# Edges stage of the graph layer: spacing work on the Pool queue between the gathers of table rows, with an SBUF tensor for it

A Trainium2 kernel in raw Bass, reviewed for correctness before it was run.

## The reference

~~~python
import numpy as np
import jax
import jax.numpy as jnp
def _softmax(x, axis=-1):
    return jax.nn.softmax(x, axis=axis)
def _gelu(x):
    return jax.nn.gelu(x, approximate=True)
def _silu(x):
    return jax.nn.silu(x)
def _sigmoid(x):
    return jax.nn.sigmoid(x)
def _layernorm(x, axis=-1, eps=1e-05):
    m = jnp.mean(x, axis=axis, keepdims=True)
    v = jnp.var(x, axis=axis, keepdims=True)
    return (x - m) / jnp.sqrt(v + eps)
def _scatter_add(tgt, idx, src, axis=0):
    return tgt.at[idx].add(src)
def _segment_sum(src, seg, n):
    return jax.ops.segment_sum(src, seg, n)
kernel_name = 'mk_gnn_ffn_d1_gnn_r8_e819bc'
def setup_inputs(seed: int=0):
    np.random.seed(seed)
    _w = jnp.asarray
    def _rec_inputs():
        import jax
        import jax.numpy as jnp
        _gk = jax.random.key(seed)
        x = -0.0002117 + 1 * jax.random.normal(jax.random.fold_in(_gk, 1), (12500, 256), jnp.float32)
        src = jax.random.randint(jax.random.fold_in(_gk, 2), (200000,), 0, 12500, jnp.int32)
        dst = jnp.minimum((12500 * jax.random.uniform(jax.random.fold_in(_gk, 3), (200000,)) ** 2.0).astype(jnp.int32), 99999)
        _o = jnp.argsort(dst, stable=True)
        src = src[_o]
        dst = dst[_o]
        return (x, src, dst)
    x, src, dst = _rec_inputs()
    def _L0_gnn_setup():
        import jax, jax.numpy as jnp
        import numpy as np
        N = 12500
        E = 200000
        D = 256
        BN_EPS = 1e-05
        key = jax.random.key(seed)
        ks = jax.random.split(key, 6)
        node_feats = jax.random.normal(ks[0], (N, D), dtype=jnp.float32)
        src = jax.random.randint(ks[1], (E,), 0, N, dtype=jnp.int64)
        dst = jax.random.randint(ks[2], (E,), 0, N, dtype=jnp.int64)
        eps = jnp.zeros((1,), dtype=jnp.float32)
        W1 = jax.random.normal(ks[3], (D, 2 * D), dtype=jnp.float32) * (1.0 / np.sqrt(D))
        b1 = jnp.zeros((2 * D,), dtype=jnp.float32)
        W2 = jax.random.normal(ks[4], (2 * D, D), dtype=jnp.float32) * (1.0 / np.sqrt(2 * D))
        b2 = jnp.zeros((D,), dtype=jnp.float32)
        gamma = jnp.ones((D,), dtype=jnp.float32)
        beta = jnp.zeros((D,), dtype=jnp.float32)
        return {'node_feats': node_feats, 'src': src, 'dst': dst, 'eps': eps, 'W1': W1, 'b1': b1, 'W2': W2, 'b2': b2, 'gamma': gamma, 'beta': beta}
    _L0_gnn_all = _L0_gnn_setup()
    _L0_gnn_in = {k: v for k, v in _L0_gnn_all.items() if k in ('eps', 'W1', 'b1', 'W2', 'b2', 'gamma', 'beta')}
    del _L0_gnn_all
    def _L0_ffn_setup():
        import math
        import jax, jax.numpy as jnp
        import numpy as np
        CAPACITY_FACTOR = 1.25
        key = jax.random.key(seed)
        ks = jax.random.split(key, 5)
        B, L, D, F, E = (8, 1024, 256, 1024, 8)
        h = jax.random.normal(ks[0], (B, L, D), dtype=jnp.float32)
        gate_w = jax.random.normal(ks[1], (D, E), dtype=jnp.float32) * 0.02
        gate_b = jnp.zeros((E,), dtype=jnp.float32)
        w1 = jax.random.normal(ks[2], (E, D, F), dtype=jnp.float32) * (1.0 / math.sqrt(D))
        b1 = jnp.zeros((E, F), dtype=jnp.float32)
        w2 = jax.random.normal(ks[3], (E, F, D), dtype=jnp.float32) * (1.0 / math.sqrt(F))
        b2 = jnp.zeros((E, D), dtype=jnp.float32)
        return {'h': h, 'gate_w': gate_w, 'gate_b': gate_b, 'w1': w1, 'b1': b1, 'w2': w2, 'b2': b2}
    _L0_ffn_all = _L0_ffn_setup()
    _L0_ffn_in = {k: v for k, v in _L0_ffn_all.items() if k in ('gate_w', 'gate_b', 'w1', 'b1', 'w2', 'b2')}
    del _L0_ffn_all
    return {'x': x, 'src': src, 'dst': dst, 'L0_gnn_eps': _L0_gnn_in['eps'], 'L0_gnn_W1': _L0_gnn_in['W1'], 'L0_gnn_b1': _L0_gnn_in['b1'], 'L0_gnn_W2': _L0_gnn_in['W2'], 'L0_gnn_b2': _L0_gnn_in['b2'], 'L0_gnn_gamma': _L0_gnn_in['gamma'], 'L0_gnn_beta': _L0_gnn_in['beta'], 'L0_ffn_gate_w': _L0_ffn_in['gate_w'], 'L0_ffn_gate_b': _L0_ffn_in['gate_b'], 'L0_ffn_w1': _L0_ffn_in['w1'], 'L0_ffn_b1': _L0_ffn_in['b1'], 'L0_ffn_w2': _L0_ffn_in['w2'], 'L0_ffn_b2': _L0_ffn_in['b2']}
def reference(x, src, dst, L0_gnn_eps, L0_gnn_W1, L0_gnn_b1, L0_gnn_W2, L0_gnn_b2, L0_gnn_gamma, L0_gnn_beta, L0_ffn_gate_w, L0_ffn_gate_b, L0_ffn_w1, L0_ffn_b1, L0_ffn_w2, L0_ffn_b2):
    import jax
    import jax.numpy as jnp
    def _L0_gnn_ref(node_feats, src, dst, eps, W1, b1, W2, b2, gamma, beta):
        import jax, jax.numpy as jnp
        import numpy as np
        N = 12500
        E = 200000
        D = 256
        BN_EPS = 1e-05
        n = node_feats.shape[0]
        neigh = jax.ops.segment_sum(node_feats[src], dst, num_segments=n)
        h = (1.0 + eps) * node_feats + neigh
        h = jax.nn.relu(h @ W1 + b1) @ W2 + b2
        mean = jnp.mean(h, axis=0)
        var = jnp.mean(jnp.square(h - mean), axis=0)
        h = (h - mean) * jax.lax.rsqrt(var + BN_EPS) * gamma + beta
        return h
    def _L0_ffn_ref(h, gate_w, gate_b, w1, b1, w2, b2):
        import math
        import jax, jax.numpy as jnp
        import numpy as np
        CAPACITY_FACTOR = 1.25
        B, L, D = h.shape
        E = gate_w.shape[1]
        T = B * L
        C = max(1, math.ceil(CAPACITY_FACTOR * T / E))
        x = h.reshape(T, D)
        logits = x @ gate_w + gate_b
        probs = jax.nn.softmax(logits, axis=-1)
        idx = jnp.argmax(probs, axis=-1)
        prb = jnp.take_along_axis(probs, idx[:, None], axis=1)[:, 0]
        one_hot = jax.nn.one_hot(idx, E, dtype=jnp.float32)
        pos = (jnp.cumsum(one_hot, axis=0) * one_hot).sum(-1).astype(jnp.int32) - 1
        kept = pos < C
        pos_safe = jnp.where(kept, pos, C)
        buf = jnp.zeros((E, C, D), dtype=h.dtype).at[idx, pos_safe].set(x, mode='drop')
        hmid = jax.nn.relu(jnp.einsum('ecd,edf->ecf', buf, w1) + b1[:, None, :])
        ybuf = jnp.einsum('ecf,efd->ecd', hmid, w2) + b2[:, None, :]
        pos_g = jnp.minimum(pos, C - 1)
        y_tok = ybuf[idx, pos_g] * (prb * kept)[:, None]
        y = y_tok.reshape(B, L, D)
        y = jnp.nan_to_num(y, nan=0.0, posinf=10000.0, neginf=-10000.0)
        return y
    x = x + _L0_gnn_ref(_layernorm(x, axis=-1), src, dst, L0_gnn_eps, L0_gnn_W1, L0_gnn_b1, L0_gnn_W2, L0_gnn_b2, L0_gnn_gamma, L0_gnn_beta)
    x = x + _L0_ffn_ref(_layernorm(x, axis=-1)[None], L0_ffn_gate_w, L0_ffn_gate_b, L0_ffn_w1, L0_ffn_b1, L0_ffn_w2, L0_ffn_b2)[0]
    return x
_drawn_inputs = setup_inputs
def setup_inputs(seed=0):
    import zlib
    import numpy as np
    out = dict(_drawn_inputs(seed))
    spreads = {'L0_gnn_b1': (0.0, 0.408),
     'L0_gnn_b2': (0.0, 0.8),
     'L0_gnn_gamma': (1.0, 0.2),
     'L0_gnn_beta': (0.0, 0.1),
     'L0_ffn_gate_b': (0.0, 0.1),
     'L0_ffn_b1': (0.0, 0.8),
     'L0_ffn_b2': (0.0, 0.613)}
    factors = {}
    for name, (base, spread) in spreads.items():
        noise = np.random.default_rng([zlib.crc32(name.encode()), seed]).standard_normal(out[name].shape)
        drawn = base * np.exp(spread * noise) if base else spread * noise
        out[name] = jnp.asarray(drawn.astype(out[name].dtype))
    for name, factor in factors.items():
        out[name] = (out[name] * factor).astype(out[name].dtype)
    return out
~~~

## The kernel before

This version passed the check below.

Parts that the change does not touch are left out, as marked.

~~~python
import itertools
import math
from contextlib import ExitStack
from dataclasses import dataclass
import numpy as np
import concourse.bass as bass
from concourse import mybir
ALU = mybir.AluOpType
ACT = mybir.ActivationFunctionType
AX = mybir.AxisListType
RMAX = bass.bass_isa.ReduceOp.max
F32 = mybir.dt.float32
F16 = mybir.dt.float16
I32 = mybir.dt.int32
P = 128
N = 12500
D = 256
NE = 200000
NX = 8
F = 1024
CAP = -(-5 * N // (4 * NX))
DK = D // P
H1 = 2 * D
H1C = H1 // P
FC = F // P
QT = 4
QN = QT * P
NQ = -(-N // QN)
NB = NQ * QT
ET = -(-NE // P)
EFULL = NE // P
ETAIL = NE - EFULL * P
GT = 8
RG = 3
UNIT_TILES = ((24, 24, 24, 24, 16, 16, 16), (14, 14, 12, 12, 12), (12,) * 4, (10,) * 4, (11, 11, 10))
GROUPS = ((96, 4), (168, 2), (328, 1))
NU = len(UNIT_TILES)
TW = 5
FIRST = tuple(sum(sum(tiles) for tiles in UNIT_TILES[:u]) for u in range(NU + 1))
HT = FIRST[NU]
PHASES = []
GROUP_OF = []
# ... lines 43 to 48 left out
HG = _group
SINGLE = 40 * RG
NG = -(-(ET - HT) // GT)
NIT = -(-NG // RG)
EP = HT + NG * GT
PT = 4
NP = EP // PT
PAD_DST = NB * P - QN + 255
HI = 98
KEY = HI * TW
OH = KEY + P
CW = P + 8
XK = 4
SLOTS = QN * -(-CAP // QN)
SG = SLOTS // QN
ROW = D + 12
R5 = 5
X_SCALE, W_SCALE, MID_SCALE = 2.0 ** 10, 2.0 ** 8, 2.0 ** 4
EPS = 1e-5
SKIP = float(1 << 24)
assert NQ % R5 == 0 and D == 2 * P and PAD_DST >= N
assert EP % PT == 0 and HT % PT == 0 and HI * P >= N and KEY <= 2 * D
MIX = 4
PIECES = 2
TILES, MIXED = {}, {}
# ... lines 74 to 82 left out
SPREAD = {n + 1: u for n, (u, i) in MIXED.items() if i == MIX - 1}
AT = {2: (9, 2), 3: (13, 1), 4: (16, 1), 5: (19, 1), 6: (21, 2), 7: (24, 0), 8: (26, 1), 9: (28, 2), 10: (30, 2),
      11: (32, 2), 12: (34, 1), 13: (36, 0), 14: (38, 0), 15: (39, 2), 16: (41, 0), 17: (42, 2), 0: (43, 1),
      18: (44, 1), 19: (45, 2), 1: (46, 1), 20: (47, 0), 21: (48, 1), 22: (49, 2), 23: (51, 0)}
ORDER = sorted(AT, key=lambda q: AT[q]) + [NQ - 1]
# ... lines 88 to 91 left out
HOT_END = QN * 2
BOUNDS = []
# ... lines 94 to 97 left out
CONSTS = 6 + len(BOUNDS)
IDLE = NB - 2 + P * P
# ... lines 100 to 124 left out
def kernel_program(nc, x, src, dst, src_tail, dst_tail, eps, W1, b1, W2, b2, gamma, beta, gate_w, gate_b,
                   w1, xb1, w2, xb2, out):
    table = nc.dram_tensor("table", (P, NB, 2 * D), F16, kind="Internal").ap()
    rows_of = nc.dram_tensor("rows_of", (P, EP), I32, kind="Internal").ap()
    targets = nc.dram_tensor("targets", (P, EP), I32, kind="Internal").ap()
    buf = nc.dram_tensor("slot_rows", (NX * SLOTS, ROW), F32, kind="Internal").ap()
    with ExitStack() as whole:
        def keep(name, shape, dt):
            return whole.enter_context(nc.sbuf_tensor(name, shape, dt))
# ... lines 134 to 140 left out
        with ExitStack() as gnn:
            def hold(name, shape, dt):
                return gnn.enter_context(nc.sbuf_tensor(name, shape, dt))
# ... lines 144 to 147 left out
            with ExitStack() as edges:
                def lend(name, shape, dt):
                    return edges.enter_context(nc.sbuf_tensor(name, shape, dt))
# ... lines 151 to 217 left out
class Norm:
    sync: object
    gpsimd: object
    scalar: object
    vector: object
# ... lines 223 to 230 left out
def stage_norm(nc, signals, x, src, dst, src_tail, dst_tail, eps, b1, b2, gamma, beta, table, rows_of, targets,
               ident, epsc, nodes, plan, halves, w1f, w2f, W1s, W2s, b1s, b2s, gam, bet):
    with ExitStack() as ctx:
        def sb(name, shape, dt):
            return ctx.enter_context(nc.sbuf_tensor(name, shape, dt))
        def sem(name):
            return signals.enter_context(nc.semaphore(name))
# ... lines 238 to 264 left out
        WRONGS = (HT - 1, HG, HT - 16, NG, NU, 1, SINGLE)
# ... lines 266 to 321 left out
        def norm_gpsimd(pool):
            nc.gpsimd.memset(src_all[:, EFULL:EP], 0).then_inc(s_pad, 1)
            nc.gpsimd.memset(dsti[:, EFULL:EP], PAD_DST).then_inc(s_pad, 1)
            nc.gpsimd.memset(epsl[:, :], EPS / X_SCALE**2).then_inc(s_epsc, 1)
            nc.gpsimd.memset(epsc[:, :], EPS).then_inc(s_const, 1)
            nc.gpsimd.memset(ident[:, :], 0.0).then_inc(s_id, 1)
            for a, b, least in BOUNDS:
                nc.gpsimd.memset(bound[:, a:b], float(least)).then_inc(s_const, 1)
            nc.gpsimd.iota(place[:, :], pattern=[[0, 1]], base=0, channel_multiplier=1,
                           allow_small_or_imprecise_dtypes=True).then_inc(s_const, 1)
            nc.gpsimd.iota(plan.base[:, :], pattern=[[P, NB]], base=0, channel_multiplier=0,
                           allow_small_or_imprecise_dtypes=True).then_inc(s_const, 1)
            nc.gpsimd.iota(plan.iota[:, :], pattern=[[1, KEY]], base=0, channel_multiplier=0,
                           allow_small_or_imprecise_dtypes=True).then_inc(s_const, 1)
            for half in range(2):
                nc.gpsimd.iota(plan.ring[:, half * P:(half + 1) * P], pattern=[[1, P]], base=0,
                               channel_multiplier=0, allow_small_or_imprecise_dtypes=True).then_inc(s_const, 1)
            pool.wait_ge(s_id, 1)
            nc.gpsimd.affine_select(out=ident[:, :], in_=ident[:, :], compare_op=ALU.not_equal, fill=1.0,
                                    base=0, pattern=[[-1, P]], channel_multiplier=1).then_inc(s_id, 1)
            pool.wait_ge(s_ends, 1)
            nc.gpsimd.partition_all_reduce(most[:, :], ends[:, :], P, RMAX).then_inc(s_most, 1)
            pool.wait_ge(s_self, 1)
            pool.wait_ge(s_id, 2)
# ... lines 346 to 368 left out
        def norm_vector(dve):
# ... lines 370 to 403 left out
            HOTS = 2 * NP
# ... lines 405 to 427 left out
                then(nc.vector.scalar_tensor_tensor(out=kone, in0=high, scalar=float(TW), in1=ends[:, hot_to],
                                                    op0=ALU.mult, op1=ALU.add))
            def windows():
                dve.wait_ge(s_most, 1)
                dve.wait_ge(s_const, CONSTS)
                hot_max = most[:, hot_to]
                then(nc.vector.tensor_scalar(hot_min, most[:, hot_from], -1.0, None, ALU.mult))
                for t0, n, g, g0 in PHASES:
                    also(nc.vector.tensor_copy(gmin[:, g0:g0 + n // g], hot_min[:, t0:t0 + n:g]))
                also(nc.vector.tensor_tensor(block8[:, :, :], cold8(0), cold8(1), ALU.max))
                also(nc.vector.tensor_tensor(wrong[0], hot_max[:, 0:HT - 1], hot_min[:, 1:HT], ALU.subtract))
                for t0, n, g, g0 in PHASES:
                    also(nc.vector.scalar_tensor_tensor(
                        out=wrong[1][:, g0:g0 + n // g], in0=hot_max[:, t0 + g - 1:t0 + n:g], scalar=-float(TW - 1),
                        in1=hot_min[:, t0:t0 + n:g], op0=ALU.add, op1=ALU.subtract))
                also(nc.vector.scalar_tensor_tensor(out=wrong[2], in0=hot_max[:, 0:HT - 16], scalar=1.0,
                                                    in1=hot_min[:, 16:HT], op0=ALU.add, op1=ALU.subtract))
                for u in range(NU):
                    also(nc.vector.scalar_tensor_tensor(
                        out=wrong[4][:, u:u + 1], in0=hot_max[:, FIRST[u + 1] - 1:FIRST[u + 1]],
                        scalar=-float(P - 1), in1=hot_min[:, FIRST[u]:FIRST[u] + 1], op0=ALU.add,
                        op1=ALU.subtract))
                also(nc.vector.tensor_scalar(wrong[5], hot_max[:, HT - 1:HT], float(HOT_END - 1), None, ALU.subtract))
                dve.wait_ge(s_rng, link[0])
                also(nc.vector.scalar_tensor_tensor(out=wrong[6], in0=block8[:, 1, 0:SINGLE], scalar=-float(P - 4),
                                                    in1=block8[:, 0, 0:SINGLE], op0=ALU.add, op1=ALU.add))
                then(nc.vector.tensor_tensor(wrong[3], block8[:, 0, :], bound, ALU.add))
                then(nc.vector.tensor_reduce(worst[:, :], ends[:, 0:sum(WRONGS)], AX.X, ALU.max))
                then(nc.vector.tensor_scalar(ok[:, :], worst[:, :], 0.0, None, ALU.is_le))
                also(nc.vector.tensor_scalar(okm1[:, :], ok[:, :], 1.0, None, ALU.subtract))
                then(nc.vector.tensor_scalar(plan.general[:, :], ok[:, :], -float(NP), float(NP), ALU.mult, ALU.add))
            def cold8(half):
                return most[:, 0:2 * NP].rearrange("p (a g) -> p a g", a=2)[:, :, HT // PT + half:NP:2]
            def words():
                also(nc.vector.tensor_scalar(block[:, 0, :], most[:, 0:NP], -1.0, None, ALU.mult))
                also(nc.vector.tensor_copy(block[:, 1, :], most[:, NP:2 * NP]))
                also(nc.vector.tensor_scalar(blocki[:, 0, :], block8[:, 0, :], -1.0, None, ALU.mult))
                then(nc.vector.tensor_copy(gmini, gmin))
                also(nc.vector.tensor_scalar(block[:, :, :], block[:, :, :], 7, None, ALU.arith_shift_right))
                then(nc.vector.tensor_scalar(blocki[:, 0, :], blocki[:, 0, :], 2, 2, ALU.arith_shift_right,
                                             ALU.logical_shift_left))
                also(nc.vector.tensor_scalar(block[:, 1, :], block[:, 1, :], 1.0, 128.0, ALU.add, ALU.mult))
                also(nc.vector.tensor_copy(plan.least[:, :], blocki[:, 0, :]))
                also(nc.vector.tensor_scalar(blocki[:, 1, :], blocki[:, 0, :], P - 1, None, ALU.bitwise_and))
                then(nc.vector.tensor_scalar(gmini, gmini, P - 1, None, ALU.bitwise_and))
                also(nc.vector.tensor_tensor(ranges_of, block[:, 0, :], block[:, 1, :], ALU.add))
                also(nc.vector.tensor_scalar(plan.cols[:, :], gmini, ok[:, 0:1], None, ALU.mult))
                also(nc.vector.tensor_scalar(plan.above[:, :], blocki[:, 1, :], place[:, 0:1], 1.0 / X_SCALE, ALU.is_le,
                                             ALU.mult))
                then(nc.vector.tensor_tensor(spani, block8[:, 1, :], plan.least[:, :], ALU.subtract))
                also(nc.vector.tensor_scalar(plan.below[:, :], plan.above[:, :], -1.0, 1.0 / X_SCALE, ALU.mult,
                                             ALU.add))
                also(nc.vector.tensor_scalar(spani, spani, 7, None, ALU.arith_shift_right))
                then(nc.vector.tensor_scalar(blocki[:, 0, :], blocki[:, 0, :], 7, None, ALU.arith_shift_right))
                then(nc.vector.tensor_scalar(spani, spani, 1.0, float(P), ALU.add, ALU.mult))
                also(nc.vector.tensor_scalar(blocki[:, 1, :], blocki[:, 1, :], -1.0, float(P), ALU.mult, ALU.add))
                dve.wait_ge(s_rng, link[0])
                then(nc.vector.tensor_scalar(blocki[:, 1, :], blocki[:, 1, :], P - 1, None, ALU.bitwise_and))
                then(nc.vector.tensor_tensor(spans, spani, blocki[:, 1, :], ALU.add))
                then(nc.vector.scalar_tensor_tensor(out=spans, in0=spans, scalar=float(P), in1=blocki[:, 0, :],
                                                    op0=ALU.mult, op1=ALU.add))
                then(nc.vector.tensor_scalar(spans, spans, float(IDLE), None, ALU.subtract))
                also(nc.vector.tensor_scalar(plan.words[:, :], spans, ok[:, 0:1], float(IDLE), ALU.mult, ALU.add))
                for u in range(NU):
                    also(nc.vector.tensor_scalar(first[:, u:u + 1], hot_min[:, FIRST[u]:FIRST[u] + 1],
                                                 ok[:, 0:1], None, ALU.mult))
                dve.wait_ge(s_rng, link[0])
                then(nc.vector.tensor_copy(plan.unit[:, :], first[:, :]))
                then(nc.vector.tensor_scalar(turnf[:, :], plan.unit[:, :], P - 1, None, ALU.bitwise_and))
                then(nc.vector.tensor_scalar(plan.upper[:, :], turnf[:, :], place[:, 0:1], 1.0 / X_SCALE, ALU.is_le,
                                             ALU.mult))
                also(nc.vector.tensor_scalar(plan.lower[:, :], plan.upper[:, :], -1.0, 1.0 / X_SCALE, ALU.mult,
                                             ALU.add))
            def columns():
                for t0, n, g, g0 in PHASES:
                    for i in range(g):
                        also(nc.vector.tensor_tensor(kone[:, t0 + i:t0 + n:g], kone[:, t0 + i:t0 + n:g],
                                                     gmin[:, g0:g0 + n // g], ALU.subtract))
                dve.wait_ge(s_rng, link[0])
                also(nc.vector.tensor_scalar(plan.key[:, :], kone, ok[:, 0:1], okm1[:, 0:1], ALU.mult, ALU.add))
                also(nc.vector.tensor_scalar(plan.cold[:, :], plan.cold[:, :], ok[:, 0:1], okm1[:, 0:1], ALU.mult,
                                             ALU.add))
            def ranges(q, j, rnd):
                if not isinstance(q, int):
                    return
                if q == 3:
                    extremes()
                if q == 4:
                    sources()
            walk(dve, [(stat, 0), (norm, 1), (low, 2), (ranges, 0)], NQ, R5)
            windows()
            words()
            columns()
            dve.wait_ge(s_rng, link[0])
            dve.sem_inc(s_plan, 1)
        return Norm(norm_sync, norm_gpsimd, norm_scalar, norm_vector, s_tab, s_kept, s_lo, s_self, s_plan, s_id)
def stage_edges(nc, norm, halves, table, rows_of, targets, buf, ident, nodes, plan, stats, w1f, w2f, W1, W2, W1s, W2s, b1s,
                b2s):
    with ExitStack() as ctx:
        def sb(name, shape, dt):
            return ctx.enter_context(nc.sbuf_tensor(name, shape, dt))
        def psum(name, shape, dt):
            return ctx.enter_context(nc.psum_tensor(name, shape, dt))
        def sem(name):
            return ctx.enter_context(nc.semaphore(name))
        OR = 6
        BANKS = 4
        LAST = P * -(-(N - (NQ - 1) * QN) // P)
        ZR = 2
        ZEROS = NX * SLOTS // (P * ZR)
        COUNT_ZEROS = -(-HI * CW // (2 * ZR * ROW))
        OWN = 17
        part = flat32(w1f).bitcast(F16)[:, 0:2 * XK * 2 * D].rearrange("p (r k d) -> p r k d", r=2, k=XK)
        tall = flat32(w2f).bitcast(F16)[:, 0:OR * OH].rearrange("p (r c) -> p r c", r=OR)
        ranges_of = flat32(w1f).bitcast(I32)[:, EP:EP + NP]
        counts = plan.counts
        got = halves.lend(F16, RG, GT, 2 * D)
        idx = halves.lend(I32, RG, GT)
        zero = halves.lend(F32, ZR * ROW)
        ends = list(itertools.accumulate((0, NX, NB, P // 2, P // 2)))
        assert ends[-1] <= ZR * ROW
        fixed = Fixed(zero[:, ends[0]:ends[1]], zero[:, ends[1]:ends[2]], zero[:, ends[2]:ends[3]].bitcast(F16),
                      zero[:, ends[3]:ends[4]].bitcast(F16))
        hot = halves.lend(F16, 2, GT, P)
        hT = sb("e_hT", [P, DK, QN], F32)
        some_rows = flat32(hT).bitcast(F16).rearrange("p (t d) -> p t d", t=PT)
        hrow = hT[:, :, :].rearrange("p k (t d) -> p (k t) d", d=D)
        mid = sb("e_mid", [P, H1C, QN], F32)
        rel = sb("e_rel", [P, 2, GT], F32)
        some = sb("e_some", [P, 2, PT], I32)
        somef = sb("e_somef", [P, PT], F32)
        sums = psum("e_sums", [P, 2, 2 * D], F32)
        tally = psum("e_tally", [P, BANKS, 2 * D], F32)
        product = tally[:, BANKS - 1, :]
        up = psum("e_up", [P, 2, QN], F32)
        s_ones = sem("e_ones")
        s_w = sem("e_w")
        s_own, s_own2, s_init = sem("e_own"), sem("e_own2"), sem("e_init")
        s_free, s_zero, s_zeroed = sem("e_free"), sem("e_zero_s"), sem("e_zeroed")
        s_idx = [sem(f"e_idx{r}") for r in range(RG)]
        s_got = [sem(f"e_got{r}") for r in range(RG)]
        s_hot, s_rel, s_sum, s_add, s_flush = sem("e_hot_s"), sem("e_rel_s"), sem("e_sum"), sem("e_add"), sem("e_flush")
        s_hrow, s_turn, s_hT, s_up, s_mid, s_down, s_h2 = (
            sem("e_hrow_s"), sem("e_turn"), sem("e_hT_s"), sem("e_up_s"), sem("e_mid_s"), sem("e_down_s"),
            sem("e_h2"))
        s_tall, s_tile, s_count, s_fold, s_blank = (
            sem("e_tall_s"), sem("e_tile"), sem("e_count"), sem("e_fold"), sem("e_blank"))
        s_part, s_used = [sem(f"e_part{h}") for h in range(2)], sem("e_used")
        s_spread, s_cleared = sem("e_spread"), sem("e_cleared")
        s_pin, s_pgot, s_phot, s_psum, s_padd, s_pfree, s_prel = (
            sem("e_pin"), sem("e_pgot"), sem("e_phot"), sem("e_psum"), sem("e_padd"), sem("e_pfree"), sem("e_prel"))
        blocks_of = nodes[:, :, :].rearrange("p q (t d) -> p (q t) d", d=D)
        def block_no(number):
            return at(nc.s_assert_within(number, 0, NB - 1, skip_runtime_bounds_check_because="stage_norm makes it"))
        def group_no(number):
            return at(nc.s_assert_within(number, 0, NG - 1, skip_runtime_bounds_check_because="an iteration's group"))
        def ring_at(shift):
            return bass.ds(nc.s_assert_within(shift, 0, P - 1, skip_runtime_bounds_check_because="a remainder"), P)
        def general_rounds(engine):
            return engine.value_load(plan.general[0:1, 0:1], min_val=0, max_val=NP)
        def block_range(engine, word):
            return engine.snap(word % 128), engine.snap(word // 128)
        def quads_at(n, r):
            return [q for q in ORDER[:-1] if AT[q] == (n, r)]
        def tiles_at(n, r):
            tiles = TILES.get(n, ())
            parts = (0, 0, 1, 2) if n in SPREAD or n == 0 else (0, 1, 2, 3)
            return tiles[len(tiles) * parts[r] // parts[RG]:len(tiles) * parts[r + 1] // parts[RG]]
        def piece_number(u, i, r, c):
            return u * (MIX * RG * PIECES + 1) + (i * RG + r) * PIECES + c
        def piece_columns(number):
            c = number % (MIX * RG * PIECES + 1)
            return c * XK, min(XK, HI - c * XK)
        def pieces_at(n, r):
            if n not in MIXED:
                return []
            u, i = MIXED[n]
            last = i == MIX - 1 and r == RG - 1
            return [piece_number(u, i, r, c) for c in range(PIECES + last)]
        with nc.Block() as block:
            @block.sync
            def _(sp):
                norm.sync(sp)
                def indices(n, r):
                    first = n * (RG * GT) + (HT + r * GT)
                    sp.dma_start(idx[:, r, :], rows_of[:, bass.ds(first, GT)]).then_inc(s_idx[r], 16)
                for r in range(RG):
                    indices(0, r)
                sp.wait_ge(norm.s_plan, 1)
                with sp.If(general_rounds(sp) > 0):
                    with sp.Fori(0, general_rounds(sp)) as g:
                        sp.wait_ge(s_pfree, g + 1)
                        sp.dma_start(some[:, 0, :], rows_of[:, at(g, PT)]).then_inc(s_pin, 16)
                        sp.dma_start(some[:, 1, :], targets[:, at(g, PT)]).then_inc(s_pin, 16)
                def next_indices(n, r):
                    sp.wait_ge(s_got[r], n * (16 * GT) + 16 * GT)
                    indices(n + 1, r)
                def clear(n):
                    sp.dma_start(buf[at(n, P * ZR), :].rearrange("(p r) d -> p (r d)", p=P), zero[:, :]).then_inc(s_zeroed, 16)
                def piece(number):
                    k, width = piece_columns(number)
                    sp.wait_ge(s_used, number + 1)
                    sp.dma_start(part[:, number % 2, 0:width, :], table[:, k:k + width, :]).then_inc(s_part[number % 2], 16)
                sp.wait_ge(s_zero, 1)
                for n in range(NIT):
                    for r in range(RG):
                        for number in pieces_at(n, r):
                            piece(number)
                        if (n + 1) * RG + r < NG:
                            next_indices(n, r)
                    if n < ZEROS // 2:
                        clear(n * 2)
                        clear(n * 2 + 1)
                sp.wait_ge(s_zeroed, 16 * ZEROS)
            @block.gpsimd
            def _(pool):
                norm.gpsimd(pool)
                pool.wait_ge(norm.s_kept, 32)
                nc.gpsimd.memset(zero[:, :], 0.0).then_inc(s_zero, 1)
                def gather(r):
                    for t in range(GT):
                        pool.indirect_dma_start(
                            got[:, r, t, :], None, table.rearrange("p h d -> (p h) d"),
                            bass.IndirectOffsetOnAxis(ap=idx[:, r, t:t + 1], axis=0)).then_inc(s_got[r], 16)
                for r in range(RG):
                    pool.wait_ge(s_idx[r], 16)
                    gather(r)
                pinned = counter(pool, "pinned", 32)
                pool.wait_ge(norm.s_plan, 1)
                with pool.If(general_rounds(pool) > 0):
                    with pool.Fori(0, general_rounds(pool)):
                        pool.wait_ge(s_pin, pinned)
                        pool.reg_add(pinned, pinned, 32)
                        for t in range(PT):
                            pool.indirect_dma_start(
                                some_rows[:, t, :], None, table.rearrange("p h d -> (p h) d"),
                                bass.IndirectOffsetOnAxis(ap=some[:, 0, t:t + 1], axis=0)).then_inc(s_pgot, 16)
                    pool.wait_ge(s_zero, 1)
                done = counter(pool, "done", 2)
                free = counter(pool, "free", 1)
                have = counter(pool, "have", 32)
                with pool.Fori(0, SINGLE // RG):
                    for r in range(RG):
                        pool.wait_ge(s_idx[r], have)
                        pool.wait_ge(s_sum, done)
                        pool.reg_add(done, done, 1)
                        gather(r)
                    pool.reg_add(have, have, 16)
                with pool.Fori(0, NG // RG - SINGLE // RG - 1):
                    for r in range(RG):
                        pool.wait_ge(s_idx[r], have)
                        pool.wait_ge(s_free, free)
                        pool.reg_add(free, free, 1)
                        gather(r)
                    pool.reg_add(have, have, 16)
                for r in range(NG % RG):
                    pool.wait_ge(s_idx[r], 16 * (NG // RG) + 16)
                    pool.wait_ge(s_free, NG - NG % RG + r + 1 - RG - SINGLE)
                    gather(r)
                pool.wait_ge(s_zeroed, 16 * ZEROS)
                pool.wait_ge(s_blank, NU * COUNT_ZEROS)
                nc.gpsimd.memset(fixed.ones[:, :], 1.0).then_inc(s_ones, 1)
                nc.gpsimd.iota(fixed.rev[:, :], pattern=[[-1, NX]], base=NX, channel_multiplier=0,
                               allow_small_or_imprecise_dtypes=True)
                nc.gpsimd.iota(fixed.node1[:, :], pattern=[[P, NB]], base=1, channel_multiplier=1,
                               allow_small_or_imprecise_dtypes=True)
                pool.wait_ge(s_ones, 1)
                nc.gpsimd.affine_select(out=fixed.tri[:, :], in_=fixed.ones[:, :], compare_op=ALU.is_ge, fill=0.0,
                                        base=0, pattern=[[1, P]], channel_multiplier=-1)
            @block.tensor
            def _(pe):
                turn = counter(pe, "turn", 1)
                pe.sem_inc(s_pfree, 1)
                pe.wait_ge(s_init, 1)
                pe.wait_ge(norm.s_plan, 1)
                pe.wait_ge(norm.s_id, 2)
                with pe.If(general_rounds(pe) > 0):
                    with pe.Fori(0, general_rounds(pe)) as g:
                        first, end_ = block_range(pe, pe.value_load(ranges_of[0:1, at(g)], min_val=0, max_val=1 << 14))
                        pe.wait_ge(s_pgot, g * (16 * PT) + 16 * PT)
                        with pe.Fori(first, end_):
                            pe.wait_ge(s_phot, turn)
                            pe.wait_ge(s_padd, turn)
                            pe.reg_add(turn, turn, 1)
                            for t in range(PT):
                                for half in range(2):
                                    ins = nc.tensor.matmul(sums[:, 0, 0:D], hot[:, 0, t, :],
                                                           some_rows[:, t, half * D:(half + 1) * D],
                                                           start=(t == 0 and half == 0), stop=(t == PT - 1 and half == 1))
                            ins.then_inc(s_psum, 1)
                        pe.wait_ge(s_psum, pe.snap(pe.snap(turn) - 1))
                        pe.sem_inc(s_pfree, 1)
                    pe.reg_mov(turn, 1)
                pe.sem_inc(s_tile, OR)
                pe.sem_inc(s_used, 2)
                left = pe.alloc_register("left")
                def gathered_once(number):
                    r, place = number % RG, (number + 1) % 2
                    pe.wait_ge(s_got[r], (number // RG + 1) * (16 * GT))
                    pe.wait_ge(s_hot, number + 1)
                    pe.wait_ge(s_add, number + 1)
                    for t in range(GT):
                        for half in range(2):
                            ins = nc.tensor.matmul(sums[:, place, 0:D], hot[:, place, t, :],
                                                   got[:, r, t, half * D:(half + 1) * D],
                                                   start=(t == 0 and half == 0), stop=(t == GT - 1 and half == 1))
                    ins.then_inc(s_sum, 1)
                def gathered(n, r):
                    word = pe.value_load(plan.words[0:1, at(n * RG + r)], min_val=0, max_val=1 << 21)
                    windows = pe.snap(word // (P * P))
                    pe.wait_ge(s_got[r], n * (16 * GT) + 16 * GT)
                    pe.reg_add(left, windows, 0)
                    with pe.Fori(0, left):
                        place = pe.snap(turn) % 2
                        pe.wait_ge(s_hot, turn)
                        pe.wait_ge(s_add, turn)
                        pe.reg_add(turn, turn, 1)
                        for t in range(GT):
                            for half in range(2):
                                ins = nc.tensor.matmul(sums[:, place, 0:D], hot[:, place, t, :],
                                                       got[:, r, t, half * D:(half + 1) * D],
                                                       start=(t == 0 and half == 0), stop=(t == GT - 1 and half == 1))
                        ins.then_inc(s_sum, 1)
                    pe.wait_ge(s_sum, turn)
                    pe.sem_inc(s_free, 1)
                def count(t):
                    group = GROUP_OF[t]
                    pe.wait_ge(s_tall, t + 1)
                    nc.tensor.matmul(tally[:, group % BANKS, 0:KEY], tall[:, t % OR, KEY:OH], tall[:, t % OR, 0:KEY],
                                     start=(t == GROUP_OF.index(group)), stop=(group not in GROUP_OF[t + 1:])
                                     ).then_inc(s_tile, 1)
                def piece(number):
                    k0, width = piece_columns(number)
                    if k0 == 0:
                        pe.wait_ge(s_fold, number // (MIX * RG * PIECES + 1) + 1)
                    pe.wait_ge(s_part[number % 2], 16 * (number // 2 + 1))
                    for k in range(width):
                        ins = nc.tensor.matmul(product, counts[:, k0 + k, 0:P], part[:, number % 2, k, :],
                                               start=(k0 + k == 0), stop=(k0 + k == HI - 1))
                    ins.then_inc(s_used, 1)
                def quad(q, width=QN):
                    k = ORDER.index(q)
                    if k > 0:
                        pe.wait_ge(s_h2, k * DK)
                    pe.wait_ge(s_hrow, k + 1)
                    for c in range(DK):
                        for t in range(QT):
                            ins = nc.tensor.transpose(up[:, c, t * P:(t + 1) * P],
                                                      hrow[:, t, c * P:(c + 1) * P], ident[:, :])
                    ins.then_inc(s_turn, 1)
                    pe.wait_ge(s_hT, k + 1)
                    for c in range(H1C):
                        if c >= 2:
                            pe.wait_ge(s_mid, k * H1C + (c - 1))
                        for j in range(DK):
# ... lines 783 to 1013 left out
class Route:
    sync: object
    gpsimd: object
    tensor: object
    scalar: object
# ... lines 1019 to 1029 left out
def stage_route(nc, signals, x, gate_w, gate_b, buf, out, ident, epsc, nodes, stats, gam, bet, w1, xb1, w2, w1f, w2f,
                b1f, halves, fixed):
    with ExitStack() as ctx:
        def sb(name, shape, dt):
            return ctx.enter_context(nc.sbuf_tensor(name, shape, dt))
        def psum(name, shape, dt):
            return ctx.enter_context(nc.psum_tensor(name, shape, dt))
        def sem(name):
            return signals.enter_context(nc.semaphore(name))
# ... lines 1039 to 1112 left out
        def route_gpsimd(pool):
            nc.gpsimd.memset(row[:, :, :, D + 3:D + 4], 0.0).then_inc(s_rows, 1)
            nc.gpsimd.memset(seen[:, :, :, :], 0.0).then_inc(s_const, 1)
            bound = pool.to_reg(NX * SLOTS - 1)
            def scatter(q, j):
# ... lines 1118 to 1208 left out
        def route_vector(dve):
# ... lines 1210 to 1256 left out
            PICK, PLACE = 6, 5
# ... lines 1258 to 1347 left out
def stage_experts(nc, route, buf, w1, xb1, w2, xb2, out, ident, w1f, w2f, b1f, halves):
    with ExitStack() as ctx:
        def sb(name, shape, dt):
            return ctx.enter_context(nc.sbuf_tensor(name, shape, dt))
        def psum(name, shape, dt):
            return ctx.enter_context(nc.psum_tensor(name, shape, dt))
        def sem(name):
            return ctx.enter_context(nc.semaphore(name))
        NS = NX * SG
        R8 = 2 * SG
        RR = 4
        RW = R8
        MB = 4
# ... lines 1361 to 1414 left out
        with nc.Block() as block:
            @block.sync
            def _(sp):
# ... lines 1418 to 1438 left out
                walk(sp, [(load, 0), (weights, 3)], NS, R8)
            @block.gpsimd
            def _(pool):
                route.gpsimd(pool)
                ready = counter(pool, "x_ready", R8 + 1 - 3)
                take, branch = tile_counts(pool)
# ... lines 1445 to 1447 left out
                def low_hidden(s, j, rnd):
                    def work():
                        if not (isinstance(s, int) and s < 2):
                            pool.wait_ge(s_down, s - 1)
                        for c in range(FC):
                            pool.wait_ge(s_mid, s * FC + c + 1)
                            nc.gpsimd.tensor_tensor(midl[:, j % 2, c, :], midf[:, c % MB, :], midh[:, j % 2, c, :],
                                                    ALU.subtract).then_inc(s_mlo, 1)
                    def skip():
# ... lines 1457 to 1471 left out
                pool.wait_ge(s_row[0], 16)
                nc.gpsimd.memset(res[0:16, 0, 0, :], 0.0).then_inc(s_still, 1)
                nc.gpsimd.memset(nowhere[:, :], N + 1).then_inc(s_still, 1)
                pool.wait_ge(s_still, 2)
                pool.indirect_dma_start(out, bass.IndirectOffsetOnAxis(ap=nowhere[:, :], axis=0), res[0:16, 0, 0, :], None,
# ... lines 1477 to 1664 left out
def kernel(x, src, dst, L0_gnn_eps, L0_gnn_W1, L0_gnn_b1, L0_gnn_W2, L0_gnn_b2, L0_gnn_gamma, L0_gnn_beta,
# ... lines 1666 to 1681 left out
    for name, a in arrays.items():
        a = np.ascontiguousarray(a)
        ins[f"in_{name}"] = a
        aps[name] = nc.dram_tensor(f"in_{name}", a.shape, mybir.dt.from_np(a.dtype), kind="ExternalInput").ap()
    out = nc.dram_tensor("out", (N, D), F32, kind="ExternalOutput").ap()
# ... lines 1687 to 1689 left out
~~~

## The change

Each gather of `GT` tiles issues eight indirect DMAs back to back from the Pool queue. The change puts a short Pool instruction after each of them, a memset of a private `[P, 96]` fp32 tensor, so that descriptor generation is spaced out. Nothing reads that tensor, so the gathered rows, the semaphore counts and the results are meant to stay as they were.

~~~diff
--- before.py
+++ after.py
@@ -554,8 +554,9 @@
         hrow = hT[:, :, :].rearrange("p k (t d) -> p (k t) d", d=D)
         mid = sb("e_mid", [P, H1C, QN], F32)
         rel = sb("e_rel", [P, 2, GT], F32)
         some = sb("e_some", [P, 2, PT], I32)
+        between = sb("e_between", [P, 96], F32)
         somef = sb("e_somef", [P, PT], F32)
         sums = psum("e_sums", [P, 2, 2 * D], F32)
         tally = psum("e_tally", [P, BANKS, 2 * D], F32)
         product = tally[:, BANKS - 1, :]
@@ -648,8 +649,9 @@
                     for t in range(GT):
                         pool.indirect_dma_start(
                             got[:, r, t, :], None, table.rearrange("p h d -> (p h) d"),
                             bass.IndirectOffsetOnAxis(ap=idx[:, r, t:t + 1], axis=0)).then_inc(s_got[r], 16)
+                        nc.gpsimd.memset(between[:, :], 0.0)
                 for r in range(RG):
                     pool.wait_ge(s_idx[r], 16)
                     gather(r)
                 pinned = counter(pool, "pinned", 32)
~~~

## The check

The check is the build for the chip, then a run in the instruction-level simulator with its race detector on. The run must end, and the outputs must be finite and agree with the reference within bounds. The ways it can end:

A. it passes
B. a data race: two accesses to the same memory (SBUF, PSUM or DRAM) that nothing orders, a PSUM bank conflict among them
C. a semaphore race: a wait that different increments can meet, or an increment or clear that is not ordered with a wait and can change what the wait sees
D. deadlock or hang: instructions wait on each other for ever, whether the build finds the cycle, the simulator stops, or the run times out
E. NaN or inf turns up in an output or on the way
F. wrong values: finite, but they differ from the reference by more than the check allows
G. a read of memory that was never written or still holds another tile's data, or an access out of bounds
H. the build refuses the kernel: no space, an operand or instruction that the hardware rules do not allow, or a check of the builder such as low-precision accumulation
I. the chip stops the program with an error

## The review, before the run

**Semaphores.** The memset carries no `then_inc`. `s_got[r]` still rises by 16 for each of `GT` = 8 DMAs, 128 per gather. This matches `pe.wait_ge(s_got[r], n * (16 * GT) + 16 * GT)` and the SP wait in `next_indices`. The counters `done`, `free` and `have` are untouched. No wait gains or loses an increment, so no deadlock and no semaphore race follows.

**Values and operands.** Nothing reads `between`, so it brings no uninitialised read and no numeric change. A Pool memset of fp32 in SBUF is legal. The PSUM layout is unchanged. With `NG` = 155 the code adds 155 × 8 = 1240 short memsets, too few to time out.

**Space.** The tensor costs 384 bytes per partition. The visible `e_` tensors were 4096 + 8192 + 64 + 32 + 16 = 12400 bytes and become 12784. If the norm temporaries at the same stack level are larger, the peak does not move. The other allocations are left out, so a refusal cannot be excluded.

**End of the stage.** The final `iota` and `affine_select` on Pool also lack increments and are used by the next stage. The end of the Block therefore already orders such instructions before the memory is reused.

**Memory under `between`.** This place deserves the least trust. `stage_norm` allocates through `ctx.enter_context(nc.sbuf_tensor(...))` and returns `Norm(...)` inside that `with`. Its tensors are therefore freed when it returns.

`stage_edges` then allocates its `e_` tensors from the same stack level. Yet the norm code runs inside the edges Block, through `norm.sync(sp)`, `norm.gpsimd(pool)` and the like. So the `e_` tensors probably overlay norm temporaries that are still in use at run time.

The old Pool code respects this. Its early gathers write only `got`, with indices from `idx`, and both come from `halves.lend`. Its first write to an `e_` tensor is `some_rows`, an alias of `hT`, after `pool.wait_ge(norm.s_plan, 1)`. SP likewise waits for `s_plan` before it fills `some`.

The new memset breaks the pattern. The first three `gather(r)` calls stand before Pool's wait on `s_plan`, so 24 memsets of `between` run with `s_kept` and `s_idx` behind them but not `s_plan`. DVE signals `s_plan` only after `windows()`, `words()` and `columns()`. Those read and write `ends`, `most`, `block8`, `block`, `first`, `turnf` and `ok`.

Pool itself signals `s_most`, which starts that tail. SP issues the first `indices` before its own wait on `s_plan`. No visible edge orders the tail before the early memsets.

`between` sits about 12384 bytes into the `e_` region. `ends` spans at least 2·NP + 2·HT = 784 + 656 = 1440 fp32, which is 5760 bytes. `most` is the same size, and `block8` and `block` add more than 4 KB. If these are norm `sb` tensors, their region reaches past 12768 bytes.

The allocation order is hidden. If a table staging ring lies at that offset, its DMAs must already be complete before the gathers, and the overlay would be harmless.

**Repeated writes of `between`.** Eight unsynchronised memsets per gather write the same bytes. The Trainium skill's GPSIMD Engine Reference says that consecutive Pool instructions are no barrier between cores, but also that each core serves its own 16 partitions. The final bytes are thus zero either way. A strict race detector could still report these writes, since no semaphore separates them.

**Later gathers.** Those in the `Fori` loops come after Pool's `s_plan` wait, so only the repeated writes are a concern there.

The likeliest first failure is a reported conflict between an early Pool memset and a DVE access to a norm temporary. If the values were allowed to continue, zeros over `ends` or `most` could also corrupt the plan.

Chances: A 0.34, B 0.53, C 0.01, D 0.01, E 0.01, F 0.02, G 0.02, H 0.05, I 0.01.

Forecast: B

## The result

The version failed with a data race.

~~~text
RaceCondition: Single-core race (core 0)
WRITE(e_between) without proper synchronization with prior op WRITE(e_between) which is Pool instruction #44, but this WRITE is only synchronized with Pool instructions through #39.
Prior Instruction I-875 :  PL Memset out=[dt.float32@e_between_set:[[96, 128], [1, 96]]] mode=Const constant=0 
Current Instruction I-879 :  PL Memset out=[dt.float32@e_between_set:[[96, 128], [1, 96]]] mode=Const constant=0 
~~~

## The repair

A later version passed the same check. Against the failing version:

~~~diff
--- before.py
+++ after.py
@@ -549,19 +549,18 @@
         fixed = Fixed(zero[:, ends[0]:ends[1]], zero[:, ends[1]:ends[2]], zero[:, ends[2]:ends[3]].bitcast(F16),
                       zero[:, ends[3]:ends[4]].bitcast(F16))
         hot = halves.lend(F16, 2, GT, P)
         hT = sb("e_hT", [P, DK, QN], F32)
         some_rows = flat32(hT).bitcast(F16).rearrange("p (t d) -> p t d", t=PT)
         hrow = hT[:, :, :].rearrange("p k (t d) -> p (k t) d", d=D)
         mid = sb("e_mid", [P, H1C, QN], F32)
         rel = sb("e_rel", [P, 2, GT], F32)
         some = sb("e_some", [P, 2, PT], I32)
-        between = sb("e_between", [P, 96], F32)
         somef = sb("e_somef", [P, PT], F32)
         sums = psum("e_sums", [P, 2, 2 * D], F32)
         tally = psum("e_tally", [P, BANKS, 2 * D], F32)
         product = tally[:, BANKS - 1, :]
         up = psum("e_up", [P, 2, QN], F32)
         s_ones = sem("e_ones")
         s_w = sem("e_w")
         s_own, s_own2, s_init = sem("e_own"), sem("e_own2"), sem("e_init")
         s_free, s_zero, s_zeroed = sem("e_free"), sem("e_zero_s"), sem("e_zeroed")
@@ -644,19 +643,19 @@
             def _(pool):
                 norm.gpsimd(pool)
                 pool.wait_ge(norm.s_kept, 32)
                 nc.gpsimd.memset(zero[:, :], 0.0).then_inc(s_zero, 1)
                 def gather(r):
                     for t in range(GT):
                         pool.indirect_dma_start(
                             got[:, r, t, :], None, table.rearrange("p h d -> (p h) d"),
                             bass.IndirectOffsetOnAxis(ap=idx[:, r, t:t + 1], axis=0)).then_inc(s_got[r], 16)
-                        nc.gpsimd.memset(between[:, :], 0.0)
+                        pool.nop(cycle_cnt=240)
                 for r in range(RG):
                     pool.wait_ge(s_idx[r], 16)
                     gather(r)
                 pinned = counter(pool, "pinned", 32)
                 pool.wait_ge(norm.s_plan, 1)
                 with pool.If(general_rounds(pool) > 0):
                     with pool.Fori(0, general_rounds(pool)):
                         pool.wait_ge(s_pin, pinned)
                         pool.reg_add(pinned, pinned, 32)
~~~

## Which parts matter

Each of these was run through the same check:

- only the part of the repair at lines 653 to 653 (from `nc.gpsimd.memset(between[:, :], 0.0)`) of the failing version: passed the check

## Why

The fault is the one added instruction inside `gather`, `nc.gpsimd.memset(between[:, :], 0.0)`. It stands in the loop `for t in range(GT):` with `GT` = 8, so one call of `gather` writes the same 96 fp32 of every partition eight times. The instruction has no `then_inc`, and `gather` contains no wait.

Take two neighbouring trips of that loop. Pool issues an indirect DMA, memsets `between`, issues the next indirect DMA, and memsets `between` again. The only increment in this sequence is that of the DMA, `.then_inc(s_got[r], 16)`. It reports the landing of gathered rows, and no Pool wait shown is on `s_got`. The waits before a call, such as `pool.wait_ge(s_idx[r], 16)`, come before all eight memsets and cannot separate them.

The second memset is therefore ordered only by its place in Pool's program. The checker does not accept that as order between two accesses to the same bytes. Its message says so: the prior op is a write of `e_between`, "which is Pool instruction #44, but this WRITE is only synchronized with Pool instructions through #39". Whatever Pool last waited for covers its instructions up to #39. Nothing it waited for covers #44. Both instructions in the message are Pool memsets with the identical access pattern `[[96, 128], [1, 96]]`, so this is a write after a write by one engine to one tensor. Which trip of which gather they belong to is not counted out here, because parts of the Pool code before them are left out.

The repair replaces the memset by `pool.nop(cycle_cnt=240)`. A nop has no SBUF operand, so no pair of accesses to `e_between` remains. This is a cure rather than a silencing: the unordered writes are gone, and since nothing ever read `between`, no result depended on them. The nop is meant to hold Pool's sequencer for 240 cycles before the next DMA is issued. The runs do not show whether it spaces them as the memset did.

The run of one part decides between the two hunks. With only the memset line replaced, and `between = sb("e_between", [P, 96], F32)` still allocated, the check passed. Deleting the declaration thus has nothing to do with the fault; it only removes a tensor that is no longer used. The run also shows that the 384 extra bytes per partition fit.

Keeping the memset, giving it a `then_inc` and making Pool wait for it before the next one would also order the pair (not run).

One question stays open. The review suspected that `e_between` shares bytes with temporaries of the norm stage that DVE still uses when the early gathers run. The check stopped at the first race, and both passing versions no longer write `between`. The evidence neither confirms nor excludes such an overlay.

## On a chip

The reported pair should do no harm on the chip. The Trainium skill's page GPSIMD Engine Reference gives each Pool core its own 16 partitions, its TensorE: Matmul & The Clock Gate page calls GPSIMD's queue strictly FIFO per core, and in the code both writes store zero in a tensor that nobody reads. Whether the early memsets would also overwrite live norm temporaries is not settled by anything shown.

## The review in hindsight

The letter was right, but the review ranked the wrong pair first. It named as likeliest "a reported conflict between an early Pool memset and a DVE access to a norm temporary". That rested on an allocation order it called hidden, and no run shows it.

The real pair was found but ranked lower: "The final bytes are thus zero either way. A strict race detector could still report these writes, since no semaphore separates them." The equal bytes were allowed to weigh against a conflict that was already complete in visible lines.

The Semaphores paragraph saw that "The memset carries no `then_inc`" and used it only to count increments. Inside `gather`, where no other compute instruction carries an increment either, the same fact also means that nothing signals the memset's completion.

The Pool code shows what same-engine order takes in this kernel. The memset of `ident` has `.then_inc(s_id, 1)`, and `pool.wait_ge(s_id, 1)` stands before the `affine_select` that rewrites it. The memset of `fixed.ones` is likewise waited for through `s_ones` before the `affine_select` that reads it. `between`, written eight times per gather with no wait inside `gather`, breaks that pattern without any need to know addresses.

## What to carry to other kernels

When an instruction is added inside a loop only for delay, list what it writes and ask what orders that write against the same write one trip earlier. Program order on one engine did not satisfy the race detector here, even for identical zeros to a tensor that nobody reads. A filler without a memory operand, here a nop with a cycle count, passed.
